# A change to a kernel

A Trainium2 kernel in raw Bass. Each change is traced through the code before it is run; then its result is given, and at the end why.

## The inputs

From the reference program:

~~~python
kernel_name = 'mk_perceiver_d2_seqx_r8_659c73'
~~~

The reference program's inputs, by name, type and shape:

~~~text
x: float32 [128, 32, 128]
ctx_1024: float32 [128, 257, 128]
L0_xattn_qkv_w: float32 [384, 128]
L0_xattn_kv_y_w: float32 [256, 128]
L0_xattn_proj_w: float32 [128, 128]
L0_xattn_proj_b: float32 [128]
L0_xattn_q_norm_w: float32 [8]
L0_xattn_k_norm_w: float32 [8]
L0_attn_Wq: float32 [128, 128]
L0_attn_bq: float32 [128]
L0_attn_Wk: float32 [128, 128]
L0_attn_bk: float32 [128]
L0_attn_Wv: float32 [128, 128]
L0_attn_bv: float32 [128]
L0_attn_Wp: float32 [128, 128]
L0_attn_bp: float32 [128]
L0_attn_lambda_q1: float32 [8, 1, 8]
L0_attn_lambda_k1: float32 [8, 1, 8]
L0_attn_lambda_q2: float32 [8, 1, 8]
L0_attn_lambda_k2: float32 [8, 1, 8]
L0_ffn_gate_w: float32 [64, 128]
L0_ffn_w_gate: float32 [64, 96, 128]
L0_ffn_w_up: float32 [64, 96, 128]
L0_ffn_w_down: float32 [64, 128, 96]
L1_xattn_W_qa: float32 [8, 128, 128]
L1_xattn_b_qa: float32 [8, 128]
L1_xattn_W_ka: float32 [8, 128, 128]
L1_xattn_b_ka: float32 [8, 128]
L1_xattn_W_va: float32 [8, 128, 128]
L1_xattn_b_va: float32 [8, 128]
L1_xattn_W_qt: float32 [8, 128, 128]
L1_xattn_b_qt: float32 [8, 128]
L1_xattn_W_kt: float32 [8, 128, 128]
L1_xattn_b_kt: float32 [8, 128]
L1_xattn_W_vt: float32 [8, 128, 128]
L1_xattn_b_vt: float32 [8, 128]
L1_xattn_W_o: float32 [8, 128, 128]
L1_xattn_b_o: float32 [8, 128]
L1_xattn_W_ffn: float32 [8, 128, 128]
L1_xattn_b_ffn: float32 [8, 128]
L1_xattn_gamma: float32 [8, 128]
L1_xattn_beta: float32 [8, 128]
L1_xattn_gating_factor: float32 [8]
L1_attn_Wq: float32 [128, 128]
L1_attn_bq: float32 [128]
L1_attn_Wk: float32 [128, 128]
L1_attn_bk: float32 [128]
L1_attn_Wv: float32 [128, 128]
L1_attn_bv: float32 [128]
L1_attn_Wo: float32 [128, 128]
L1_attn_bo: float32 [128]
L1_ffn_ln1_g: float32 [128]
L1_ffn_ln1_b: float32 [128]
L1_ffn_w_qkv: float32 [128, 384]
L1_ffn_b_qkv: float32 [384]
L1_ffn_w_o: float32 [128, 128]
L1_ffn_b_o: float32 [128]
L1_ffn_ln2_g: float32 [128]
L1_ffn_ln2_b: float32 [128]
L1_ffn_gate_w: float32 [128, 8]
L1_ffn_gate_b: float32 [8]
L1_ffn_W1: float32 [8, 128, 512]
L1_ffn_b1: float32 [8, 512]
L1_ffn_W2: float32 [8, 512, 128]
L1_ffn_b2: float32 [8, 128]
~~~

## The kernel

This version passes the check below. Parts that the changes do not touch are left out, as marked.

~~~python
import concourse.bass as bass
from concourse import mybir
from contextlib import ExitStack
from concourse.alu_op_type import AluOpType as ALU
FP32 = mybir.dt.float32
FP32R = mybir.dt.float32r
ACT = mybir.ActivationFunctionType
AX = mybir.AxisListType
P = 128
B, N, D = 128, 32, 128
M = 257
BT = P // N
TILES = B // BT
SLOTS = 4
MANY = 8
WIDE = 512
LN_EPS, RMS_EPS = 1e-5, 1e-6
SQUARES = ["x_q", "x_k", "x_v", "c_k", "c_v", "x_o",
# ... lines 19 to 21 left out
           "m_q", "m_k", "m_v", "m_o"]
COLS = ["x_qn", "x_kn", "a_bq", "a_bk",
        "y_bqa", "y_bqas", "y_bqt", "y_bqts", "y_bka", "y_bkas", "y_bkt", "y_bkts", "y_gamma", "y_beta",
# ... lines 25 to 31 stand in the diff
        if k == name:
            return at, w
        at += w
    raise KeyError(name)
def load_four(nc, eng, row, at, top):
    return nc.values_load_multi_w_load_instructions(row[:, at:at + 4], engines=(eng,), min_val=0, max_val=top,
                                                     skip_runtime_bounds_check_because="the table is clamped when it is made")[1]
class Signal:
    def __init__(self, sem, per=1, first=0):
        self.sem, self.per, self.first = sem, per, first
    def upto(self, tile, n=None):
        return tile * self.per + (self.per if n is None else n) + self.first
    def given(self, tile, n=None):
        value = self.upto(tile, n)
        return not isinstance(value, int) or value > 0
def bc(ap, shape):
    return ap.broadcast_to(list(shape))
def copy(pool, out, in_, one):
    for _ in in_.shape[2:]:
        one = one.unsqueeze(1)
    return pool.tensor_tensor(out, in_, bc(one, in_.shape), ALU.mult)
def signals(nc, prefix, names):
    out = {}
    for item in names.split():
        name, *more = item.split(":")
        out[name] = Signal(nc.alloc_semaphore(name=f"{prefix}_{name}"), *map(int, more))
    return out
def release(nc, *groups):
    nc.clear_and_free_semaphores([signal.sem for group in groups for signal in group])
    nc.all_engine_barrier()
# ... lines 62 to 71 left out
def moments(dve, S, buf, slots, i, src, n="", after=None, each=True):
# ... lines 73 to 79 left out
            dve.wait_ge(S["done"].sem, S["done"].upto(t - len(slots)))
# ... lines 81 to 83 left out
    for s, t in slots:
        ins = dve.bn_aggr(mean[:, s, :], stats[:, s, :])
    ins.then_inc(S["mean" + n].sem, 1)
def normalize(dve, S, buf, slots, i, src, dst, n=""):
    _, mean, rstd = buf
# ... lines 89 to 91 left out
                          ALU.mult).then_inc(S["normed" + n].sem, 1)
def self_attention(nc, sh, prefix, cfg):
    x, W, cols, rows = sh["x"], sh["W"], sh["cols"], sh["rows"]
    ident, own4, quad = sh["ident"], sh["own4"], sh["quad"]
# ... lines 96 to 105 left out
    def row(k):
        return rows[:, ROWS.index(cfg[k]), :]
    twice = cfg.get("twice")
    S = signals(nc, prefix, "stats mean log rstd normed stats2 mean2 log2 rstd2 normed2 xT_turned xT qk_made q k "
                "kbd q_zeroed v_made vbd scored maxed shifted p inv p_turned pT mixed scaled biased o "
                "o_turned oT projected with_bias done:1:4")
    r = cfg.get("route")
    if r:
# ... lines 114 to 116 left out
        E, TOP, RK = r.E, r.TOP, P + r.E
    with ExitStack() as ctx:
        def sb(name, *shape):
            return ctx.enter_context(nc.sbuf_tensor(f"{prefix}_{name}", [P, SLOTS, *shape], FP32))
# ... lines 121 to 123 left out
        xn, xT = sb("xn", D), sb("xT", D)
# ... lines 125 to 131 left out
        if r:
            def rb(name, *shape):
                return ctx.enter_context(nc.sbuf_tensor(f"{prefix}r_{name}", [P, SLOTS, *shape], FP32))
# ... lines 135 to 144 left out
        ps = ctx.enter_context(nc.psum_tensor(f"{prefix}_ps", [P, SLOTS, 2, WIDE], FP32))
        block = ctx.enter_context(nc.Block())
# ... lines 147 to 164 left out
        if r:
            @block.sync
            def _(sp):
# ... lines 168 to 173 stand in the diff
                slots, _, _ = pair_of(j)
                for s, t in slots:
                    pe.wait_ge(R["normed"].sem, R["normed"].upto(t))
                    if j + 2 < STEPS:
                        pe.wait_ge(S["vbd"].sem, S["vbd"].upto(t + SLOTS))
# ... lines 179 to 184 left out
                    pe.wait_ge(R["xT"].sem, R["xT"].upto(t))
# ... lines 186 to 202 left out
                    pe.wait_ge(S["normed"].sem, S["normed"].upto(t))
                    pe.transpose(ps[:, s, 0, 0:P], xn[:, s, :], ident).then_inc(S["xT_turned"].sem, 1)
            def queries_and_keys(slots):
                for s, t in slots:
                    pe.wait_ge(S["xT"].sem, S["xT"].upto(t))
# ... lines 208 to 212 left out
            def values(slots):
                for s, t in slots:
                    for b in range(BT):
                        for h in range(HG):
                            mm = pe.matmul(ps[h * N:(h + 1) * N, s, 0, b * D:(b + 1) * D],
                                           xT[:, s, b * N:(b + 1) * N], w("v"), start=True, stop=True)
                    mm.then_inc(S["v_made"].sem, 1)
# ... lines 220 to 305 left out
                    act.wait_ge(S["xT_turned"].sem, S["xT_turned"].upto(t))
# ... lines 307 to 310 left out
                        act.activation(xT[:, s, :], ps[:, s, 0, 0:P], ACT.Copy).then_inc(S["xT"].sem, 1)
# ... lines 312 to 320 left out
                        act.activation(r_xT[:, s, :], ps[:, s, 0, 0:P], ACT.Copy).then_inc(R["xT"].sem, 1)
                    else:
                        act.activation(r_xT[:, s, :], ps[:, s, 0, 0:P], ACT.Identity, bias=r.bias, scale=r.scale)\
                            .then_inc(R["xT"].sem, 1)
# ... lines 325 to 395 left out
        def _(pool):
# ... lines 397 to 408 left out
                                       ALU.add).then_inc(S["done"].sem, 1)
# ... lines 410 to 412 left out
            def step(j, place, prev=True, more=True):
                if prev:
                    residual(slots_of(j - 1, 1 - place))
                keys(slots_of(j + 1, 1 - place))
            def finish():
                residual(slots_of(STEPS - 2, 0))
# ... lines 419 to 428 stand in the diff
        def _(dve):
            if cfg.get("lambda"):
                lam = ctx.enter_context(nc.sbuf_tensor(f"{prefix}_lam", [P, 1], FP32))
# ... lines 432 to 435 left out
            dve.sem_inc(S["done"].sem, SLOTS)
            acc = sh["acc"]
# ... lines 438 to 449 left out
            def values(slots):
                for s, t in slots:
                    dve.wait_ge(S["v_made"].sem, S["v_made"].upto(t))
                    v = ps[:, s, 0, :].rearrange("p (b h d) -> p b h d", b=BT, h=H)
                    dve.tensor_tensor(vbd[:, s, :, :, 0:HD], v, bc(quad.unsqueeze(1).unsqueeze(3), (P, BT, H, HD)),
                                      ALU.mult).then_inc(S["vbd"].sem, 1)
# ... lines 456 to 489 left out
                    dve.wait_ge(S["done"].sem, S["done"].upto(t - SLOTS))
# ... lines 491 to 495 left out
                    dve.wait_ge(S["done"].sem, S["done"].upto(t))
# ... lines 497 to 528 left out
                    ins = dve.tensor_tensor(r.bases[:, t, :], ps[:, s, 0, RK:RK + E], sh["region"][:, 0:E], ALU.add)
# ... lines 530 to 575 left out
                    .then_inc(R["share"].sem, 1)
                dve.wait_ge(R["share"].sem, R["share"].upto(j))
# ... lines 578 to 580 left out
                    dve.tensor_tensor(res[:, t, :], res[:, t, :], y1[:, s, :], ALU.add).then_inc(S["done"].sem, 1)
            def start():
                if r:
                    dve.tensor_copy(r.upper[:, :], sh["upper"])
# ... lines 585 to 643 left out
    step = Signal(nc.alloc_semaphore(name="lambda_step"))
# ... lines 645 to 664 left out
    x, W, cols, rows = sh["x"], sh["W"], sh["cols"], sh["rows"]
    ident, quad, pick, batch, same8 = sh["ident"], sh["quad"], sh["pick"], sh["batch"], sh["same8"]
# ... lines 667 to 678 left out
    S = signals(nc, "x", f"k_made:{BT} k_squared:{BT} kss:{BT} k_log:{BT} k_root:{BT} k:{BT} v_made:{BT} v:{BT} "
                f"kx_in:{BT} scored:{BT} maxed:{UN} exped:{UN} kept:{UN} turned:{UN} pT:{UN} mixed:{BT} "
                "stats mean log rstd normed xT_turned xT qk_made qk_squared qk_kept qkss qk_log qk_root qkn own_q "
                "q_wide own_made own_kept vx px_turned pxT mixed_all inv maskinv last_scaled spread spread_last masked halved "
                "summed o_made o_parts oT projected with_bias done")
    ctx_in = [Signal(nc.alloc_semaphore(name=f"x_ctx_in{s}"), 16) for s in range(2)]
    with ExitStack() as ctx:
        def sb(name, *shape):
            return ctx.enter_context(nc.sbuf_tensor(f"x_{name}", [P, *shape], FP32))
# ... lines 688 to 691 left out
        xn, xT = sb("xn", D), sb("xT", D)
# ... lines 693 to 706 left out
        ps_x = ctx.enter_context(nc.psum_tensor("x_ps_x", [P, WIDE], FP32))
        ps_y = ctx.enter_context(nc.psum_tensor("x_ps_y", [P, WIDE], FP32))
        block = ctx.enter_context(nc.Block())
# ... lines 710 to 725 left out
            def load(t, s):
                if S["v_made"].given(t - 2):
                    sp.wait_ge(S["v_made"].sem, S["v_made"].upto(t - 2))
                sp.dma_start(ctxT[:, s, :, :], d["ctx"][:, bass.ds(t * BT, BT), :]).then_inc(ctx_in[s].sem, 16)
# ... lines 730 to 807 left out
            def values(t, s, b):
                pe.wait_ge(S["k_log"].sem, S["k_log"].upto(t, b + 1))
                for c in range(MC):
                    mm = pe.matmul(ps_y[:, c * D:(c + 1) * D], ctxT[:, s, b, c * P:(c + 1) * P], w("c_v"),
                                   start=True, stop=True)
                mm.then_inc(S["v_made"].sem, 1)
# ... lines 814 to 819 left out
                pe.wait_ge(S["normed"].sem, S["normed"].upto(t))
                pe.transpose(ps_x[:, 0:P], xn[:, :], ident).then_inc(S["xT_turned"].sem, 1)
            def own_qk(t):
                pe.wait_ge(S["xT"].sem, S["xT"].upto(t))
# ... lines 824 to 944 left out
                act.wait_ge(S["xT_turned"].sem, S["xT_turned"].upto(t))
                act.activation(xT[:, :], ps_x[:, 0:P], ACT.Copy).then_inc(S["xT"].sem, 1)
# ... lines 947 to 1011 left out
                copy(pool, pl[:, s, 2 * p:2 * p + 2, b:b + 1], prob[:, p, :, ML:M], sh["one"]).then_inc(S["kept"].sem, 1)
# ... lines 1013 to 1077 left out
                    .then_inc(S["done"].sem, 1)
# ... lines 1079 to 1155 left out
                    dve.wait_ge(S["normed"].sem, S["normed"].upto(t - 1))
# ... lines 1157 to 1163 left out
                    dve.wait_ge(S["xT_turned"].sem, S["xT_turned"].upto(t - 1))
                dst = xn[:, :] if isinstance(t, int) else xn[:, :].unsqueeze(1)
                dve.tensor_scalar(dst, tile_of(x, t), mean[:, 0:1], rstd[:, :], ALU.subtract, ALU.mult)\
                    .then_inc(S["normed"].sem, 1)
# ... lines 1168 to 1250 left out
    x, W, cols, rows = sh["x"], sh["W"], sh["cols"], sh["rows"]
    ident, quad, pick, acc = sh["ident"], sh["quad"], sh["pick"], sh["acc"]
# ... lines 1253 to 1261 left out
    S = signals(nc, "y", f"ka_made:{BT} kt_made:{BT} ka_parts:{BT} kt_parts:{BT} ka:{BT} kt:{BT} v_made:{BT} v:{BT} "
                f"scored:{UN} maxed:{UN} exped:{UN} kept:{UN} turned:{UN} pT:{UN} mixed:{UN} "
                "stats mean log rstd normed z_kept xT_turned xT q_made q_parts qa qt wide_a wide_t last_made "
                "vl_biased vl pl_turned plT mixed_all inv maskinv masked o_made oT projected with_bias done "
                "last_zeroed last_kept row_masks:3 w_rounded ctx_rounded:4 ctx_split:4 rope_in gate_in gate_exped gate:4 "
                "weighed summed gathered")
    rows_in = [Signal(nc.alloc_semaphore(name=f"y_rows_in{s}"), 16 * TOP1) for s in range(2)]
    ctx_in = [Signal(nc.alloc_semaphore(name=f"y_ctx_in{s}"), 16) for s in range(2)]
    with ExitStack() as ctx:
        def sb(name, *shape, p=P, dt=FP32):
            return ctx.enter_context(nc.sbuf_tensor(f"y_{name}", [p, *shape], dt))
# ... lines 1273 to 1284 left out
        xn, xT = sb("xn", D), sb("xT", D)
# ... lines 1286 to 1295 left out
        picked, weighed, summed = sb("picked", 2, TOP1 * D), sb("weighed", TOP1, D), sb("summed", D)
        idy, w8, ys = sh["idy"], sh["w8"], d["ys"]
# ... lines 1298 to 1300 left out
        ps_x = ctx.enter_context(nc.psum_tensor("y_ps_x", [P, WIDE], FP32))
        ps_y = ctx.enter_context(nc.psum_tensor("y_ps_y", [P, WIDE], FP32))
        block = ctx.enter_context(nc.Block())
# ... lines 1304 to 1315 left out
            def load(t, s):
                if S["v_made"].given(t - 2):
                    sp.wait_ge(S["v_made"].sem, S["v_made"].upto(t - 2))
                sp.dma_start(ctxT[:, s, :, :], d["ctx"][:, bass.ds(t * BT, BT), :]).then_inc(ctx_in[s].sem, 16)
# ... lines 1320 to 1400 left out
            def values(t, s, j):
                pe.wait_ge(S["kt_parts"].sem, S["kt_parts"].upto(t, j + 1))
                for c in range(MC):
                    mm = products(pe, ps_x[:, c * 2 * D:(c + 1) * 2 * D], ctx_parts(s, j, c * P, (c + 1) * P),
                                  w_parts("y_va", "y_vt"))
                mm.then_inc(S["v_made"].sem, 1)
# ... lines 1407 to 1895 left out
def feed_forward(nc, sh):
    x, acc, W, cols, rows = sh["x"], sh["acc"], sh["W"], sh["cols"], sh["rows"]
    g, b = COLS.index("y_gamma"), COLS.index("y_beta")
    S = signals(nc, "z", "stats mean log rstd normed turned xT made biased relued done:1:8")
    with ExitStack() as ctx:
        def sb(name, *shape):
            return ctx.enter_context(nc.sbuf_tensor(f"z_{name}", [P, MANY, *shape], FP32))
        stats, mean, rstd, logv = sb("stats", 6), sb("mean", 2), sb("rstd", 1), sb("logv", 1)
        xn, xT, y1, y2 = sb("xn", D), sb("xT", D), sb("y1", D), sb("y2", D)
        ps = ctx.enter_context(nc.psum_tensor("z_ps", [P, MANY, WIDE], FP32))
        block = ctx.enter_context(nc.Block())
        @block.tensor
        def _(pe):
            with pe.Fori(0, TILES // MANY) as i:
                slots = [(s, i * MANY + s) for s in range(MANY)]
                for s, t in slots:
                    pe.wait_ge(S["normed"].sem, S["normed"].upto(t))
                    pe.transpose(ps[:, s, 0:P], xn[:, s, :], sh["ident"]).then_inc(S["turned"].sem, 1)
                for s, t in slots:
                    pe.wait_ge(S["xT"].sem, S["xT"].upto(t))
                    pe.matmul(ps[:, s, P:2 * P], xT[:, s, :], W[:, SQUARES.index("y_f"), :], start=True, stop=True)\
                        .then_inc(S["made"].sem, 1)
# ... lines 1918 to 1931 left out
        def _(pool):
            with pool.Fori(0, TILES // MANY) as i:
                for s in range(MANY):
                    t = i * MANY + s
                    pool.wait_ge(S["relued"].sem, S["relued"].upto(t))
                    pool.tensor_tensor(x[:, bass.ds(t, 1), :], x[:, bass.ds(t, 1), :], y2[:, s:s + 1, :], ALU.add)\
                        .then_inc(S["done"].sem, 1)
        @block.vector
        def _(dve):
            dve.sem_inc(S["done"].sem, MANY)
            with dve.Fori(0, TILES // MANY) as i:
                slots = [(s, i * MANY + s) for s in range(MANY)]
                moments(dve, S, (stats, mean, rstd), slots, i, lambda s, t: acc[:, t, :])
                normalize(dve, S, (stats, mean, rstd), slots, i, lambda s, t: acc[:, t, :], lambda s, t: xn[:, s, :])
                for s, t in slots:
                    dve.wait_ge(S["made"].sem, S["made"].upto(t))
                    dve.tensor_tensor(y1[:, s, :], ps[:, s, P:2 * P], rows[:, ROWS.index("y_bf"), :], ALU.add)\
                        .then_inc(S["biased"].sem, 1)
    release(nc, S.values())
E1, F1, TOP1 = 64, 96, 8
E2, F2, TOP2 = 8, 512, 2
GROUP = 4
GROUPS = TILES // GROUP
LOWEST = -3e38
REGION = B * N + P
BLOCK = P
BLOCKS, BLOCKS2 = 320, 72
# ... lines 1959 to 1964 stand in the diff
            return ctx.enter_context(nc.sbuf_tensor(f"{prefix}_{name}", [p, *shape], dt))
        BF = mybir.dt.bfloat16
        self.prefix, self.E, self.TOP, self.BLOCKS, self.LATE, self.xs = prefix, E, TOP, BLOCKS, LATE, xs
# ... lines 1968 to 1974 stand in the diff
        self.masks, self.bases = sb("masks", TILES, E, dt=BF), sb("bases", TILES, E)
# ... lines 1976 to 1986 stand in the diff
    zeroed = [Signal(nc.alloc_semaphore(name=f"{prefix}_zeroed{q}"), 16) for q in range(2)]
    FIRST = E * 3 // 4
    step = Signal(nc.alloc_semaphore(name=f"{prefix}_step"))
    with ExitStack() as ctx:
        def sb(name, *shape, dt=FP32, p=P):
            return ctx.enter_context(nc.sbuf_tensor(f"{prefix}_{name}", [p, *shape], dt))
        BF = mybir.dt.bfloat16
        cnt, cmp, nb, nb_bf = sb("cnt", 1, p=E), sb("cmp", STARTS, p=E), sb("nb", 1, p=E), sb("nb_bf", P, dt=BF, p=E)
# ... lines 1995 to 2001 stand in the diff
        def _(pe):
            pe.matmul(ps[0:E, 0, 0:1], r.carry_bf[:, :], r.ones[:, 0:1], start=True, stop=True)
            pe.matmul(ps[0:1, 4, 0:E], r.ones[:, 0:1], r.carry_bf[:, :], start=True, stop=True)\
                .then_inc(S["counted"].sem, 1)
            pe.wait_ge(S["blocks"].sem, S["blocks"].upto(0))
            pe.matmul(ps[0:E, 1, 0:1], r.upper[0:E, 0:E], nb_bf[:, 0:1], start=True, stop=True)
            pe.matmul(ps[:, 5, 0:E], nb_bf[:, :], r.upper[0:E, 0:E], start=True, stop=True).then_inc(S["first"].sem, 1)
            pe.wait_ge(S["ends"].sem, S["ends"].upto(0))
            pe.matmul(ps[0:1, 2, 0:BLOCKS], r.ones[0:E, 0:1], ind[:, :], start=True, stop=True)
            pe.matmul(ps[0:1, 3, 0:BLOCKS], nb_bf[:, 0:1], ind[:, :], start=True, stop=True).then_inc(S["started"].sem, 1)
        @block.sync
        def _(sp):
            sp.wait_ge(S["zeros"].sem, S["zeros"].upto(0))
            sp.wait_ge(S["tails"].sem, S["tails"].upto(0))
# ... lines 2016 to 2022 stand in the diff
            act.wait_ge(S["zeros"].sem, S["zeros"].upto(0))
            act.wait_ge(S["tails"].sem, S["tails"].upto(0))
            for e in range(FIRST, E):
                at = act.value_load(tails[0:1, e:e + 1], min_val=e * REGION, max_val=e * REGION + B * N)
                act.dma_start(xs[bass.ds(at, BLOCK), :], zeros[:, :]).then_inc(zeroed[1].sem, 16)
# ... lines 2028 to 2037 stand in the diff
            dve.scalar_tensor_tensor(tails[:, :], ps[0:1, 4, 0:E], -1.0, sh["region"][0:1, 0:E], ALU.add, ALU.add)\
                .then_inc(S["tails"].sem, 1)
# ... lines 2040 to 2049 left out
            dve.tensor_scalar(ind[:, :], sh["blocks"][0:E, 0:BLOCKS], last[:, 0:1], None, ALU.is_ge).then_inc(S["ends"].sem, 1)
            dve.wait_ge(S["started"].sem, S["started"].upto(0))
            dve.tensor_scalar(line[:, 0, :], ps[0:1, 2, 0:BLOCKS], float(REGION), None, ALU.mult)
            dve.tensor_scalar(line[:, 1, :], ps[0:1, 2, 0:BLOCKS], float(E - 1), None, ALU.min)
            dve.tensor_scalar(line[:, 2, :], ps[0:1, 2, 0:BLOCKS], float(E), None, ALU.is_lt)
            dve.tensor_tensor(line[:, 3, :], sh["blocks"][0:1, 0:BLOCKS], ps[0:1, 3, 0:BLOCKS], ALU.subtract).then_inc(step.sem, 1)
            dve.wait_ge(step.sem, step.upto(3))
# ... lines 2057 to 2064 stand in the diff
            dve.tensor_tensor(vals[:, :, :], r.bases[:, :, :], bc(shift[:, :].unsqueeze(1), (P, TILES, E)), ALU.add)\
                .then_inc(step.sem, 1)
            dve.wait_ge(step.sem, step.upto(6))
            dve.tensor_tensor(vals[:, :, :], vals[:, :, :], r.masks[:, :, :], ALU.mult).then_inc(step.sem, 1)
            dve.wait_ge(step.sem, step.upto(7))
            for t in range(TILES):
                ins = dve.max(tops[:, t, :], vals[:, t, :])
            ins.then_inc(step.sem, 1)
# ... lines 2073 to 2079 stand in the diff
            return ctx.enter_context(nc.sbuf_tensor(f"f_{name}", [p, *shape], dt))
        x, ident = sh["x"], sh["ident"]
        weights, tab = sb("weights", E1, 2 * F1 + D), r.tab
        xs, ys = d["xs"], d["ys"]
        held = Signal(nc.alloc_semaphore(name="f_weights_in"), 16)
        place_blocks(nc, sh, r, lambda act: act.dma_start(weights[:, :, :], d["w_one"]).then_inc(held.sem, 16))
        S = signals(nc, "fe", "xT_turned xT up_made silu hid h_turned hT down_made y_kept")
        x_in = [Signal(nc.alloc_semaphore(name=f"fe_x_in{s}"), 32) for s in range(RING)]
        y_out = [Signal(nc.alloc_semaphore(name=f"fe_y_out{s}"), 16) for s in range(RING)]
        with ExitStack() as inner:
            def sbi(name, *shape):
                return inner.enter_context(nc.sbuf_tensor(f"fe_{name}", [P, *shape], FP32))
            xg, yk = sbi("xg", RING, 2, D), sbi("yk", RING, 2, D)
            xT, hT = sbi("xT", 2, 2 * P), sbi("hT", 2, 2 * P)
            act_g, hid = sbi("act", 2, 2, F1), sbi("hid", 2, 2, F1)
            ps_x = inner.enter_context(nc.psum_tensor("fe_ps_x", [P, 2, WIDE], FP32))
# ... lines 2096 to 2102 left out
            def _(sp):
                at = {}
                def load(j):
                    s = j % RING
                    if j >= RING:
                        sp.wait_ge(S["xT_turned"].sem, S["xT_turned"].upto(j - RING))
                    if j % 2 == 0:
                        at[j], at[j + 1] = (lambda v: (v[0:2], v[2:4]))(
                            load_four(nc, mybir.EngineType.SP, tab[0:1, 0, :], 2 * j, E1 * REGION - BLOCK))
                    for c in range(2):
                        sp.dma_start(xg[:, s, c, :], xs[bass.ds(at[j][c], BLOCK), :]).then_inc(x_in[s].sem, 16)
                for j in range(PAIRS):
                    load(j)
# ... lines 2116 to 2168 left out
            def _(act):
# ... lines 2170 to 2182 left out
                def store(j):
                    s = j % RING
                    act.wait_ge(S["y_kept"].sem, S["y_kept"].upto(j))
                    act.dma_start(ys[j * 2 * BLOCK:(j + 1) * 2 * BLOCK, :].rearrange("(c p) d -> p c d", p=P),
                                  yk[:, s, :, :]).then_inc(y_out[s].sem, 16)
# ... lines 2188 to 2199 left out
            def _(dve):
# ... lines 2201 to 2213 left out
                def keep_y(j):
# ... lines 2215 to 2218 left out
                    dve.tensor_copy(yk[:, s, :, :], halves(ps_y, b, D)).then_inc(S["y_kept"].sem, 1)
                for j in range(-3, PAIRS):
                    if j + 3 < PAIRS:
                        keep_xT(j + 3)
                    if 0 <= j + 2 < PAIRS:
                        hidden(j + 2)
# ... lines 2225 to 2230 stand in the diff
    xs, ys = d["xs2"], d["ys2"]
# ... lines 2232 to 2253 stand in the diff
            block = inner.enter_context(nc.Block())
            @block.sync
            def _(sp):
                for j in range(BLOCKS2):
# ... lines 2258 to 2265 stand in the diff
                expert = {}
                def find(j):
                    expert[j // 4] = load_four(nc, mybir.EngineType.PE, tab[0:1, 1, :], j, E2 - 1)
                def turn_x(j):
                    b, s = j % 2, j % RING
# ... lines 2271 to 2277 stand in the diff
                    if j >= 2:
                        pe.wait_ge(S["up_kept"].sem, S["up_kept"].upto(j - 2))
                    pe.matmul(ps_u[:, b, :], xT[:, b, :], w1[:, bass.ds(expert[j // 4][j % 4], 1), :], start=True, stop=True)\
                        .then_inc(S["up_made"].sem, 1)
# ... lines 2282 to 2311 left out
            def _(act):
# ... lines 2313 to 2320 left out
                def relu(j):
                    b = j % 2
                    act.wait_ge(S["h_turned"].sem, S["h_turned"].upto(j))
                    if j >= 2:
# ... lines 2325 to 2350 stand in the diff
                        expert[j // 4] = load_four(nc, mybir.EngineType.DVE, tab[0:1, 1, :], j, E2 - 1)
                    dve.wait_ge(S["up_made"].sem, S["up_made"].upto(j))
                    if j >= 2:
                        dve.wait_ge(S["h_turned"].sem, S["h_turned"].upto(j - 2))
# ... lines 2355 to 2357 left out
                def keep_y(j):
                    b, s = j % 2, j % RING
                    dve.wait_ge(S["down_made"].sem, S["down_made"].upto(j))
                    if j >= RING:
                        dve.wait_ge(y_out[s].sem, y_out[s].upto(j // RING - 1))
                    dve.tensor_tensor(yk[:, s:s + 1, :], ps_y[:, b:b + 1, 0:D], b2[:, bass.ds(expert[j // 4][j % 4], 1), :], ALU.add)\
                        .then_inc(S["y_kept"].sem, 1)
                dve.wait_ge(held.sem, held.upto(0))
                for j in range(-2, BLOCKS2):
# ... lines 2367 to 2402 stand in the diff
                    sp.dma_start(table[:, n * RUN:(n + 1) * RUN, :], acc[:, n * RUN:(n + 1) * RUN, :])\
                        .then_inc(stored.sem, 16)
                sp.wait_ge(stored.sem, stored.upto(TILES // RUN - 1))
# ... lines 2406 to 2411 left out
def perceiver(nc, d, out, phases="xafybme"):
    with ExitStack() as ctx:
        def sb(name, shape):
            return ctx.enter_context(nc.sbuf_tensor(name, shape, FP32))
        sh = {}
        x = sb("x", [P, TILES, D])
        W = sb("W", [P, len(SQUARES), D])
        cols = sb("cols", [P, len(COLS)])
        rows = sb("rows", [P, len(ROWS), D])
        consts = sb("consts", [P, sum(CONSTS.values())])
        lam_in, lam_prod, lam_sum = sb("lam_in", [P, 256]), sb("lam_prod", [P, 128]), sb("lam_sum", [P, 32])
        sh.update(x=x, W=W, cols=cols, rows=rows, lam_in=lam_in[:, :], lam_prod=lam_prod[:, :],
                  lam_sum=lam_sum[:, :], acc=sb("acc", [P, TILES, D]), w8=sb("w8", [P, TILES, TOP1]),
                  idy=ctx.enter_context(nc.sbuf_tensor("idy", [P, TILES, TOP1], mybir.dt.uint32)))
        sh["lambda_capped"] = Signal(nc.alloc_semaphore(name="lambda_capped"))
        sh["lambda_exped"] = Signal(nc.alloc_semaphore(name="lambda_exped"))
        for k in CONSTS:
            at, n = const_offset(k)
# ... lines 2430 to 2442 left out
            def _(sp):
                sp.dma_start(x[:, :, :], d["x"].rearrange("(t p) d -> p t d", p=P)).then_inc(loaded, 16)
                sp.dma_start(W[:, 0:first, :], d["squares"][:, 0:first, :]).then_inc(loaded, 16)
                sp.dma_start(cols[:, :], d["cols"]).then_inc(loaded, 16)
                sp.dma_start(consts[:, :], d["consts"]).then_inc(loaded, 16)
                sp.dma_start(rows[:, 0:1, :], d["rows"][0:1, :].partition_broadcast(P)).then_inc(loaded, 16)
                sp.wait_ge(loaded, 80)
            @block.vector
            def _(dve):
                dve.memset(eps[:, 0:1], LN_EPS)
                dve.memset(eps[:, 1:2], RMS_EPS)
            @block.scalar
            def _(act):
                act.preload_act_table_set("natural_log_exp_and_others")
        if "x" in phases:
            cross_attention_one(nc, sh, d)
        with ExitStack() as routed:
            r = Routing(nc, routed, sh, d, "f", E1, TOP1, BLOCKS, 4, d["xs"], sh["acc"], d["gate_one"], None,
                        share=sh["w8"], idy=sh["idy"])
# ... lines 2462 to 2466 left out
        if "b" in phases:
            self_attention(nc, sh, "b", B_CFG)
        with ExitStack() as routed:
# ... lines 2470 to 2475 stand in the diff
    return w.reshape((w.shape[0] // 2, 2) + w.shape[1:])[:, ::-1].reshape(w.shape)
def _constants():
    import numpy as np
    p = np.arange(P)
    c = {
# ... lines 2481 to 2490 left out
        "one": np.ones((P, 1)),
        "upper": p[:, None] < p[None, :],
        "region": np.tile(np.arange(E1) * REGION + 1, (P, 1)),
# ... lines 2494 to 2499 stand in the diff
    inv = 1.0 / 10000.0 ** (np.arange(0, hd, 2, dtype=np.float32) / np.float32(hd))
    angle = np.arange(M, dtype=np.float32)[None, :] * inv.astype(np.float32)[p % hd % 8][:, None]
    sign = np.where(p % 2 == 0, -1.0, 1.0)[:, None]
    rope = np.stack([np.cos(angle), np.sin(angle) * sign], axis=1).astype(np.float32)
    return np.concatenate([c[k].astype(np.float32) for k in CONSTS], axis=1), rope
def _layout(i):
# ... lines 2506 to 2529 left out
    row = {"x_bo": i["L0_xattn_proj_b"], "a_bv": i["L0_attn_bv"], "a_bo": i["L0_attn_bp"],
# ... lines 2531 to 2549 left out
def kernel(**inputs):
    import concourse.bacc as _bacc
    from concourse.bass_utils import run_bass_kernel_spmd as _run
    nc = _bacc.Bacc("TRN2", target_bir_lowering=False, num_devices=1)
    arrays = _layout(inputs)
# ... lines 2555 to 2562 stand in the diff
    r = _run(nc, [{k + "_dram": v for k, v in arrays.items()}], core_ids=[0])
    return r.results[0]["out"].reshape(B, N, D)
~~~

## The check

Each version is built for the chip and then run in the instruction-level simulator with its race detector on. The run must end, and the outputs must be finite and agree with the reference within bounds. A version can fail by a data race, a semaphore race, a deadlock, NaN or inf, wrong values, a read of memory that it has not written, or a refusal by the build. The simulator fills memory that was never written with NaN and refuses most reads of bytes that still belong to an earlier tile. The race detector takes semaphore waits and drains, with what follows from them, as order. Queue order serves between TensorE's matmuls and transposes, except in the row-tile case below; on another engine it does not order a compute instruction's write after an earlier compute instruction's read, whatever the distance. It also counts as data races, when nothing orders them, two engines on one PSUM bank and 32-partition quadrant, reads included; two matmuls from different row tiles of one tiling mode into one bank and quadrant; and two Pool instructions in which different Q7 cores both read or both write the same 16 partitions, the cores being counted from each operand's start partition. A wait on an engine's compute instruction covers its earlier compute instructions. Most reads of SBUF or PSUM bytes last written under another tensor's name are refused, padding included.

## Change 1, to the kernel above

~~~diff
--- before.py
+++ after.py
@@ -25,7 +25,7 @@
         "b_bq", "b_bk", "m_bq", "m_bk", "m_g1", "m_b1", "m_g2", "m_b2"]
 ROWS = ["x_bo", "a_bv", "a_bo", "y_bva", "y_bvt", "y_bo", "y_bf", "b_bv", "b_bo", "m_bv", "m_bo"]
 CONSTS = {"ident": 128, "same8": 128, "head8": 16, "head16": 8, "head8s": 16, "head16q": 4, "quad": 16, "own4": 4, "own4s": 4,
-          "pick": 32, "batch": 4, "iota": 8, "one": 1, "upper": 128, "region": 64, "starts": 32, "blocks": 320}
+          "pick": 32, "batch": 4, "iota": 8, "one": 1, "upper": 128, "region": 64, "starts": 32, "blocks": 320, "places": 136}
 def const_offset(name):
     at = 0
     for k, w in CONSTS.items():
@@ -168,6 +168,8 @@
                 sp.dma_start(r.gate_w[:, :], r.gate_w_from).then_inc(R["gate_in"].sem, 16)
                 if not r.first:
                     sp.dma_start(r.gate_b[:, :], r.gate_b_from.partition_broadcast(P)).then_inc(R["gate_in"].sem, 16)
+                if r.load:
+                    r.load(sp)
         @block.tensor
         def _(pe):
             def route_logits(j):
@@ -419,10 +421,11 @@
                 residual(slots_of(STEPS - 1, 1))
             if r:
                 pool.memset(qT[:, :, :, :], 0.0).then_inc(S["q_zeroed"].sem, 1)
+                r.number(pool, sh)
                 for j in range(STEPS - r.LATE):
                     pool.wait_ge(R["slots"].sem, R["slots"].upto(j))
                     for t in (j * PAIR, j * PAIR + 1):
-                        r.scatter(pool, t)
+                        r.scatter(pool, t, sh)
                 return
             run(pool, start, step, finish)
         @block.vector
@@ -1959,6 +1962,7 @@
 PAIRS = BLOCKS // 2
 STARTS = B * N // BLOCK
 RING = 8
+LONG = D + 4
 class Routing:
     def __init__(self, nc, ctx, sh, d, prefix, E, TOP, BLOCKS, LATE, xs, normed, gate_w, gate_b, share=None, idy=None, scale=None, bias=None):
         def sb(name, *shape, dt=FP32, p=P):
@@ -1968,7 +1972,12 @@
         self.first, self.scale, self.bias = scale is None, scale, bias
         self.gate_w_from, self.gate_b_from = gate_w, gate_b
         self.gate_w, self.gate_b = sb("gate_w", E), sb("gate_b", E)
-        self.normed = sb("rows", TILES, D) if normed is None else normed
+        self.normed, self.copies, self.width = normed, None, D
+        if normed is None:
+            rows, self.copies, self.width = sb("rows", TILES, LONG), sb("copies", SLOTS, LONG), LONG
+            self.rows, self.normed = rows, rows[:, :, 0:D]
+            self.copied = Signal(nc.alloc_semaphore(name=f"{prefix}_copied"))
+            self.sent = [Signal(nc.alloc_semaphore(name=f"{prefix}_sent{c}"), 16) for c in range(SLOTS)]
         self.idx = sb("idx", TILES, 8, dt=mybir.dt.uint32)
         self.idy = sb("idy", TILES, 8, dt=mybir.dt.uint32) if idy is None else idy
         self.share = sb("share", TILES, TOP) if share is None else share
@@ -1976,11 +1985,35 @@
         self.carry, self.carry_bf = sb("carry", E), sb("carry_bf", E, dt=BF)
         self.upper, self.ones = sb("upper", P, dt=BF), sb("ones", P, dt=BF)
         self.tab = sb("tab", 2, BLOCKS, dt=mybir.dt.int32, p=1)
+        self.weights, self.load = None, None
         self.scattered = Signal(nc.alloc_semaphore(name=f"{prefix}_scattered"), 16)
-    def scatter(self, pool, t):
-        for k in range(self.TOP):
+    def number(self, pool, sh):
+        if self.copies is not None:
+            copy(pool, self.rows[:, :, D:LONG], bc(sh["places"][:, 0:TILES].unsqueeze(2), (P, TILES, LONG - D)), sh["one"])
+    def scatter(self, pool, t, sh):
+        def send(k, row, done):
             pool.indirect_dma_start(out=self.xs, out_offset=bass.IndirectOffsetOnAxis(ap=self.idx[:, t, k:k + 1], axis=0),
-                                    in_=self.normed[:, t, :], in_offset=None).then_inc(self.scattered.sem, 16)
+                                    in_=row, in_offset=None).then_inc(done.sem, 16)
+        if self.copies is None:
+            for k in range(self.TOP):
+                send(k, self.normed[:, t, :], self.scattered)
+            return
+        c = t % SLOTS
+        if t >= SLOTS:
+            pool.wait_ge(self.sent[c].sem, self.sent[c].upto(t // SLOTS - 1))
+        copy(pool, self.copies[:, c:c + 1, 0:D], self.normed[:, t:t + 1, :], sh["one"])
+        copy(pool, self.copies[:, c:c + 1, D:LONG], bc(sh["places"][:, TILES + t:TILES + t + 1].unsqueeze(2), (P, 1, LONG - D)),
+             sh["one"]).then_inc(self.copied.sem, 1)
+        pool.wait_ge(self.copied.sem, self.copied.upto(t))
+        send(0, self.rows[:, t, :], self.scattered)
+        send(1, self.copies[:, c, :], self.sent[c])
+    def all_sent(self, pool):
+        if self.copies is None:
+            pool.wait_ge(self.scattered.sem, self.scattered.upto(TILES * self.TOP - 1))
+            return
+        pool.wait_ge(self.scattered.sem, self.scattered.upto(TILES - 1))
+        for c in range(SLOTS):
+            pool.wait_ge(self.sent[c].sem, self.sent[c].upto(TILES // SLOTS - 1))
 def place_blocks(nc, sh, r, load):
     prefix, E, TOP, BLOCKS, xs, tab, idy = r.prefix, r.E, r.TOP, r.BLOCKS, r.xs, r.tab, r.idy
     S = signals(nc, prefix, "zeros tails counted cmp blocks first ends started table")
@@ -1995,7 +2028,7 @@
         shift, vals, tops = sb("shift", E), sb("vals", TILES, E), sb("tops", TILES, 8)
         last, ind = sb("last", 1, p=E), sb("ind", BLOCKS, dt=BF, p=E)
         line = sb("line", 4, BLOCKS, p=1)
-        tails, zeros = sb("tails", E, dt=mybir.dt.int32, p=1), sb("zeros", D)
+        tails, zeros = sb("tails", E, dt=mybir.dt.int32, p=1), sb("zeros", r.width)
         ps = ctx.enter_context(nc.psum_tensor(f"{prefix}_ps", [P, MANY, WIDE], FP32))
         block = ctx.enter_context(nc.Block())
         @block.tensor
@@ -2016,7 +2049,9 @@
             for e in range(FIRST):
                 at = sp.value_load(tails[0:1, e:e + 1], min_val=e * REGION, max_val=e * REGION + B * N)
                 sp.dma_start(xs[bass.ds(at, BLOCK), :], zeros[:, :]).then_inc(zeroed[0].sem, 16)
-            sp.wait_ge(zeroed[0].sem, zeroed[0].upto(FIRST - 1))
+            if r.copies is not None:
+                sp.dma_start(xs[E * REGION:E * REGION + BLOCK, :], zeros[:, :]).then_inc(zeroed[0].sem, 16)
+            sp.wait_ge(zeroed[0].sem, zeroed[0].upto(FIRST if r.copies is not None else FIRST - 1))
         @block.scalar
         def _(act):
             load(act)
@@ -2028,10 +2063,13 @@
             act.wait_ge(zeroed[1].sem, zeroed[1].upto(E - FIRST - 1))
         @block.gpsimd
         def _(pool):
-            pool.memset(zeros[:, :], 0.0).then_inc(S["zeros"].sem, 1)
+            ins = pool.memset(zeros[:, 0:D], 0.0)
+            if r.copies is not None:
+                ins = pool.memset(zeros[:, D:LONG], float(2 ** 20))
+            ins.then_inc(S["zeros"].sem, 1)
             for t in range(TILES - 2 * r.LATE, TILES):
-                r.scatter(pool, t)
-            pool.wait_ge(r.scattered.sem, r.scattered.upto(TILES * TOP - 1))
+                r.scatter(pool, t, sh)
+            r.all_sent(pool)
         @block.vector
         def _(dve):
             dve.wait_ge(S["counted"].sem, S["counted"].upto(0))
@@ -2057,8 +2095,15 @@
             dve.scalar_tensor_tensor(line[:, 0, :], line[:, 3, :], float(BLOCK), line[:, 0, :], ALU.mult, ALU.add)\
                 .then_inc(step.sem, 1)
             dve.wait_ge(step.sem, step.upto(4))
+            dve.tensor_copy(tab[:, 1, :], line[:, 1, :])
+            if r.copies is not None:
+                dve.scalar_tensor_tensor(line[:, 3, :], line[:, 0, :], float(-E * REGION), line[:, 2, :], ALU.add, ALU.mult)\
+                    .then_inc(step.sem, 1)
+                dve.wait_ge(step.sem, step.upto(5))
+                dve.tensor_scalar(tab[:, 0, :], line[:, 3, :], float(E * REGION), None, ALU.add).then_inc(S["table"].sem, 1)
+                dve.wait_ge(S["table"].sem, S["table"].upto(0))
+                return
             dve.tensor_tensor(tab[:, 0, :], line[:, 0, :], line[:, 2, :], ALU.mult)
-            dve.tensor_copy(tab[:, 1, :], line[:, 1, :])
             dve.scalar_tensor_tensor(shift[:, :], ps[:, 5, 0:E], float(BLOCK), sh["region"][:, 0:E], ALU.mult, ALU.subtract)\
                 .then_inc(step.sem, 1)
             dve.wait_ge(step.sem, step.upto(5))
@@ -2073,7 +2118,7 @@
             dve.wait_ge(step.sem, step.upto(8))
             dve.tensor_copy(idy[:, :, :], tops[:, :, :]).then_inc(S["table"].sem, 1)
             dve.wait_ge(S["table"].sem, S["table"].upto(0))
-    release(nc, S.values(), zeroed, [r.scattered, step])
+    release(nc, S.values(), zeroed, [r.scattered, step], [r.copied, *r.sent] if r.copies is not None else [])
 def experts_one(nc, sh, d, r):
     with ExitStack() as ctx:
         def sb(name, *shape, dt=FP32, p=P):
@@ -2225,6 +2270,17 @@
                     if j >= 0:
                         keep_y(j)
         release(nc, S.values(), x_in, y_out, [held])
+def expert_weights(nc, ctx, d, r):
+    def sb(name, *shape):
+        return ctx.enter_context(nc.sbuf_tensor(f"g_{name}", [P, *shape], FP32))
+    w1, w2, b1, b2 = sb("w1", E2, F2), sb("w2", E2, F2 // P, D), sb("b1", E2, F2), sb("b2", E2, D)
+    held = Signal(nc.alloc_semaphore(name="g_weights_in"), 64)
+    def load(sp):
+        sp.dma_start(w1[:, :, :], d["w1"]).then_inc(held.sem, 16)
+        sp.dma_start(w2[:, :, :, :], d["w2"]).then_inc(held.sem, 16)
+        sp.dma_start(b1[:, :, :], d["b1"].partition_broadcast(P)).then_inc(held.sem, 16)
+        sp.dma_start(b2[:, :, :], d["b2"].partition_broadcast(P)).then_inc(held.sem, 16)
+    r.weights, r.load = (w1, w2, b1, b2, held), load
 def experts_two(nc, sh, d, out, r):
     K = F2 // P
     x, acc, ident, cols = sh["x"], sh["acc"], sh["ident"], sh["cols"]
@@ -2232,22 +2288,17 @@
     with ExitStack() as ctx:
         def sb(name, *shape, dt=FP32, p=P):
             return ctx.enter_context(nc.sbuf_tensor(f"g_{name}", [p, *shape], dt))
-        share, idy, tab = r.share, r.idy, r.tab
-        w1, w2, b1, b2 = sb("w1", E2, F2), sb("w2", E2, K, D), sb("b1", E2, F2), sb("b2", E2, D)
-        held = Signal(nc.alloc_semaphore(name="g_weights_in"), 64)
-        def load(act):
-            act.dma_start(w1[:, :, :], d["w1"]).then_inc(held.sem, 16)
-            act.dma_start(w2[:, :, :, :], d["w2"]).then_inc(held.sem, 16)
-            act.dma_start(b1[:, :, :], d["b1"].partition_broadcast(P)).then_inc(held.sem, 16)
-            act.dma_start(b2[:, :, :], d["b2"].partition_broadcast(P)).then_inc(held.sem, 16)
-        place_blocks(nc, sh, r, load)
-        S = signals(nc, "ge", "xT_turned xT up_made up_kept h_turned hid down_made y_kept")
+        share, tab = r.share, r.tab
+        w1, w2, b1, b2, held = r.weights
+        place_blocks(nc, sh, r, lambda act: None)
+        S = signals(nc, "ge", "xT_turned xT up_made up_kept h_turned hid down_made y_kept placed")
         x_in = [Signal(nc.alloc_semaphore(name=f"ge_x_in{s}"), 16) for s in range(RING)]
         y_out = [Signal(nc.alloc_semaphore(name=f"ge_y_out{s}"), 16) for s in range(RING)]
         with ExitStack() as inner:
             def sbi(name, *shape):
                 return inner.enter_context(nc.sbuf_tensor(f"ge_{name}", [P, *shape], FP32))
-            xg, yk = sbi("xg", RING, D), sbi("yk", RING, D)
+            xg, yk = sbi("xg", RING, LONG), sbi("yk", RING, D)
+            place = inner.enter_context(nc.sbuf_tensor("ge_place", [P, RING], mybir.dt.uint32))
             xT, up_s, hid = sbi("xT", 2, P), sbi("up", 2, K, P), sbi("hid", 2, K, P)
             ps_x, ps_u, ps_h, ps_y = (inner.enter_context(nc.psum_tensor(f"ge_ps_{n}", [P, 2, WIDE], FP32))
                                       for n in ("x", "u", "h", "y"))
@@ -2258,8 +2309,9 @@
                     s = j % RING
                     if j >= RING:
                         sp.wait_ge(S["xT_turned"].sem, S["xT_turned"].upto(j - RING))
+                        sp.wait_ge(S["placed"].sem, S["placed"].upto(j - RING))
                     if j % 4 == 0:
-                        at = load_four(nc, mybir.EngineType.SP, tab[0:1, 0, :], j, E2 * REGION - BLOCK)
+                        at = load_four(nc, mybir.EngineType.SP, tab[0:1, 0, :], j, E2 * REGION)
                     sp.dma_start(xg[:, s, :], xs[bass.ds(at[j % 4], BLOCK), :]).then_inc(x_in[s].sem, 16)
             @block.tensor
             def _(pe):
@@ -2271,7 +2323,7 @@
                     pe.wait_ge(x_in[s].sem, x_in[s].upto(j // RING))
                     if j >= 2:
                         pe.wait_ge(S["xT"].sem, S["xT"].upto(j - 2))
-                    pe.transpose(ps_x[:, b, 0:P], xg[:, s, :], ident).then_inc(S["xT_turned"].sem, 1)
+                    pe.transpose(ps_x[:, b, 0:P], xg[:, s, 0:D], ident).then_inc(S["xT_turned"].sem, 1)
                 def up(j):
                     b = j % 2
                     pe.wait_ge(S["xT"].sem, S["xT"].upto(j))
@@ -2325,26 +2377,32 @@
                         act.wait_ge(S["down_made"].sem, S["down_made"].upto(j - 2))
                     act.activation(hid[:, b, :, :], ps_h[:, b, :].rearrange("p (k n) -> p k n", k=K), ACT.Relu)\
                         .then_inc(S["hid"].sem, 1)
-                def store(j):
-                    s = j % RING
-                    act.wait_ge(S["y_kept"].sem, S["y_kept"].upto(j))
-                    act.dma_start(ys[j * BLOCK:(j + 1) * BLOCK, :], yk[:, s, :]).then_inc(y_out[s].sem, 16)
                 for j in range(-3, BLOCKS2):
                     if j + 3 < BLOCKS2:
                         keep_xT(j + 3)
                     if 0 <= j + 1 < BLOCKS2:
                         relu(j + 1)
-                    if j >= 1:
-                        store(j - 1)
-                store(BLOCKS2 - 1)
-                for s in range(RING):
-                    act.wait_ge(y_out[s].sem, y_out[s].upto(BLOCKS2 // RING - 1))
             @block.gpsimd
             def _(pool):
                 pool.tensor_tensor(acc[:, :, :], acc[:, :, :], x[:, :, :], ALU.add)
+                for j in range(BLOCKS2):
+                    s = j % RING
+                    pool.wait_ge(S["placed"].sem, S["placed"].upto(j))
+                    pool.wait_ge(S["y_kept"].sem, S["y_kept"].upto(j))
+                    pool.indirect_dma_start(out=ys, out_offset=bass.IndirectOffsetOnAxis(ap=place[:, s:s + 1], axis=0),
+                                            in_=yk[:, s, :], in_offset=None).then_inc(y_out[s].sem, 16)
+                for s in range(RING):
+                    pool.wait_ge(y_out[s].sem, y_out[s].upto(BLOCKS2 // RING - 1))
             @block.vector
             def _(dve):
                 expert = {}
+                def keep_place(j):
+                    s = j % RING
+                    dve.wait_ge(x_in[s].sem, x_in[s].upto(j // RING))
+                    if j >= RING:
+                        dve.wait_ge(y_out[s].sem, y_out[s].upto(j // RING - 1))
+                    dve.tensor_tensor(place[:, s:s + 1], xg[:, s, D:D + 1],
+                                      sh["places"][:, TOP2 * TILES + j:TOP2 * TILES + j + 1], ALU.min).then_inc(S["placed"].sem, 1)
                 def keep_up(j):
                     b = j % 2
                     if j % 4 == 0:
@@ -2367,36 +2425,38 @@
                     if j + 2 < BLOCKS2:
                         keep_up(j + 2)
                     if j >= 0:
+                        keep_place(j)
                         keep_y(j)
         release(nc, S.values(), x_in, y_out, [held])
         S = signals(nc, "gg", "halved added")
-        SLOT, RUN = 8, 4
-        rows_in = [Signal(nc.alloc_semaphore(name=f"gg_rows_in{s}"), 16 * TOP2) for s in range(SLOT)]
+        RUN = 4
+        rows_in = [Signal(nc.alloc_semaphore(name=f"gg_rows_in{k}"), 16) for k in range(TOP2)]
         stored = Signal(nc.alloc_semaphore(name="gg_stored"), 16)
-        picked = sb("picked", SLOT, TOP2, D)
+        picked = sb("picked", TOP2, TILES, D)
+        parts = ys[0:TOP2 * B * N, :].rearrange("(k t p) d -> p k t d", k=TOP2, p=P)
         with nc.Block() as block:
-            @block.gpsimd
-            def _(pool):
-                for t in range(TILES):
-                    s = t % SLOT
-                    if t >= SLOT:
-                        pool.wait_ge(S["added"].sem, S["added"].upto(t - SLOT))
-                    for k in range(TOP2):
-                        pool.indirect_dma_start(out=picked[:, s, k, :], out_offset=None, in_=ys,
-                                                in_offset=bass.IndirectOffsetOnAxis(ap=idy[:, t, k:k + 1], axis=0))\
-                            .then_inc(rows_in[s].sem, 16)
+            @block.scalar
+            def _(act):
+                for n in range(TILES // RUN):
+                    act.dma_start(picked[:, 1, n * RUN:(n + 1) * RUN, :], parts[:, 1, n * RUN:(n + 1) * RUN, :])\
+                        .then_inc(rows_in[1].sem, 16)
             @block.vector
             def _(dve):
                 for t in range(TILES):
-                    s = t % SLOT
-                    dve.wait_ge(rows_in[s].sem, rows_in[s].upto(t // SLOT))
-                    dve.scalar_tensor_tensor(acc[:, t, :], picked[:, s, 0, :], share[:, t, 0:1], acc[:, t, :], ALU.mult,
+                    if t % RUN == 0:
+                        dve.wait_ge(rows_in[0].sem, rows_in[0].upto(t // RUN))
+                    dve.scalar_tensor_tensor(acc[:, t, :], picked[:, 0, t, :], share[:, t, 0:1], acc[:, t, :], ALU.mult,
                                              ALU.add).then_inc(S["halved"].sem, 1)
+                    if t % RUN == 0:
+                        dve.wait_ge(rows_in[1].sem, rows_in[1].upto(t // RUN))
                     dve.wait_ge(S["halved"].sem, S["halved"].upto(t))
-                    dve.scalar_tensor_tensor(acc[:, t, :], picked[:, s, 1, :], share[:, t, 1:2], acc[:, t, :], ALU.mult,
+                    dve.scalar_tensor_tensor(acc[:, t, :], picked[:, 1, t, :], share[:, t, 1:2], acc[:, t, :], ALU.mult,
                                              ALU.add).then_inc(S["added"].sem, 1)
             @block.sync
             def _(sp):
+                for n in range(TILES // RUN):
+                    sp.dma_start(picked[:, 0, n * RUN:(n + 1) * RUN, :], parts[:, 0, n * RUN:(n + 1) * RUN, :])\
+                        .then_inc(rows_in[0].sem, 16)
                 table = out.rearrange("(t p) d -> p t d", p=P)
                 for n in range(TILES // RUN):
                     sp.wait_ge(S["added"].sem, S["added"].upto((n + 1) * RUN - 1))
@@ -2470,6 +2530,7 @@
             g, b = COLS.index("m_g2"), COLS.index("m_b2")
             r = Routing(nc, routed, sh, d, "g", E2, TOP2, BLOCKS2, 1, d["xs2"], None, d["gate_two"], d["gate_b"],
                         scale=cols[:, g:g + 1], bias=cols[:, b:b + 1])
+            expert_weights(nc, routed, d, r)
             self_attention(nc, sh, "m", dict(M_CFG, route=r))
             experts_two(nc, sh, d, out, r)
 def _swap(w):
@@ -2494,6 +2555,7 @@
         "starts": np.tile(np.arange(STARTS) * BLOCK, (P, 1)),
         "blocks": np.tile(np.arange(BLOCKS), (P, 1)),
         "iota": np.tile(np.arange(E2), (P, 1)),
+        "places": p[:, None] + P * np.arange(TOP2 * TILES + BLOCKS2)[None, :],
         "batch": p[:, None] // N == np.arange(BT)[None, :],
     }
     hd = 16
@@ -2555,8 +2617,8 @@
     d = {k: nc.dram_tensor(k + "_dram", v.shape, mybir.dt.from_np(v.dtype), kind="ExternalInput").ap()
          for k, v in arrays.items()}
     d["xs"] = nc.dram_tensor("f_xs", (E1 * REGION, D), FP32, kind="Internal").ap()
-    d["xs2"] = nc.dram_tensor("g_xs", (E2 * REGION, D), FP32, kind="Internal").ap()
-    d["ys2"] = nc.dram_tensor("g_ys", (BLOCKS2 * BLOCK, D), FP32, kind="Internal").ap()
+    d["xs2"] = nc.dram_tensor("g_xs", (E2 * REGION + BLOCK, LONG), FP32, kind="Internal").ap()
+    d["ys2"] = nc.dram_tensor("g_ys", (TOP2 * B * N + BLOCKS2 * BLOCK, D), FP32, kind="Internal").ap()
     d["ys"] = nc.dram_tensor("f_ys", (BLOCKS * BLOCK, D), FP32, kind="Internal").ap()
     out = nc.dram_tensor("out", (B * N, D), FP32, kind="ExternalOutput").ap()
     perceiver(nc, d, out)
~~~

### Trace

1. The hunks in order.
- CONSTS gains "places" with 136 columns.
- The route's SP block calls `r.load(sp)`.
- The route's Pool block calls `r.number` and passes `sh` to `r.scatter`.
- LONG = 132. `Routing` makes `rows` [TILES, 132], `copies` [4, 132], `copied` and `sent[0..3]`.
- `scatter` sends k=0 from `rows` and k=1 from `copies`; `all_sent` is new.
- `place_blocks`: `zeros` has `r.width` columns, one more zero block goes to row E*REGION, memset values change, the table is built another way with an early return, and `release` takes more semaphores.
- `expert_weights` holds w1, w2, b1, b2 and `held` from before the "m" attention.
- `experts_two`: `xg` is 132 wide, `place` and "placed" are new, Pool stores by indirect scatter, ACT's stores go.
- The final gather becomes plain loads into `picked` [2, 32, 128], from SP and ACT, on `rows_in[0]` and `rows_in[1]`.
- xs2 and ys2 change shape.

2. Constant width. TILES = 128/4 = 32, so TOP2*TILES + BLOCKS2 = 64 + 72 = 136, as declared. The one consts DMA loads it with the others. The largest value, 127 + 128*135 = 17407, is exact in fp32.

3. Is `copies` rewritten while a DMA reads it? At t=0..3 there is no wait and slots 0..3 are fresh. At t=4, c=0, `sent[0].upto(0)` = 16, which is the full count of tile 0's send. At t=31, c=3, the wait is `upto(6)` = 112, after seven sends, each gated by the previous one. Each `sent[c]` has one DMA in flight. The send itself follows `copied` ≥ t+1, which covers both copies and the earlier `number` write. `rows[:, t, 0:D]` is guarded by `R["slots"]` in the route; tiles 30 and 31 follow in the next block. DVE's columns 0..127 and Pool's 128..131 do not overlap. The operand ranks agree: [P,1,4] against `one` unsqueezed once and broadcast.

4. `scattered` now gets one increment per tile. It is waited on once, at `upto(31)` = 512, which is all 32 DMAs. `all_sent` waits for 128 on each `sent`, eight sends each. Every send is thus complete before `release`.

5. Zero blocks. For E=8, FIRST = 6: SP issues six DMAs and the new one, and waits for `upto(6)` = 112 = 7*16. Rows 33792..33919 fit in xs2's E2*REGION + 128 rows. The source is 132 wide like the destination, and both memsets precede the "zeros" increment. A tail block starts at the expert's count, so it does not touch scattered rows.

6. Table counts. The wait at `step.upto(4)` is 5. The new `scalar_tensor_tensor` makes 6, and the wait at `upto(5)` is 6. Then `tab[:, 0, :]` is written and "table" waited on. A live block gives (line0 - 33792)*1 + 33792 = line0; a dead one gives 33792, the block of 2^20 marks. `load_four`'s limit was raised to E2*REGION to match. The early return leaves only `idy`'s work undone, and `experts_two` no longer reads `idy`.

7. Weights. `held` has per=64 and four DMAs of 16, so `upto(0)` = 64 is the full count. The names g_w1 and so on now live from before attention until the routed stack closes. The weights take 52 KiB per partition; the attention's buffers are largely left out, so a total cannot be formed.

8. `keep_place`. At j=0 it waits `x_in[0]` ≥ 16, then writes `place[:, 0]`. At j=8 it also waits `y_out[0]` ≥ 16, so the scatter that read that offset column has finished. SP's load of j=8 waits `placed` ≥ 1 and `xT_turned` ≥ 1, so `xg` slot 0 is free. At j=71, s=7, the waits are 144 and 128. Real rows carry p + 128*(32k + t) < 8192; marked rows become 8192 + 128j + p, at most 17407, and ys2 has 8192 + 9216 = 17408 rows. No destination repeats.

9. Can the new Pool loop block? Pool needs placed(j) and y_kept(j). DVE at j needs x(j), y_out(j-8) and up_made(j+2); SP has loaded up to j+7 before needing placed(j). No cycle appears. ACT's removed stores took their `y_out` waits along, and Pool now does the closing waits at `upto(8)` = 144, nine scatters a slot.

10. Layout of the final read. `parts` maps row k*4096 + t*128 + p to [p, k, t], the numbering that `number` and `scatter` stored. Whether idx's k order equals share's rests on left-out lines; the old `idy` came from `dve.max` over masked bases.

11. The final loads' semaphores. Does each DVE wait name one DMA? ACT runs `for n in range(TILES // RUN)` with `.then_inc(rows_in[1].sem, 16)`: eight DMAs, no wait between them. SP does the same on `rows_in[0]`. DVE waits at t=0 for `upto(0)` = 16, at t=4 for 32, at t=16 for 80, at t=28 for 128.

12. By the Trainium skill's DMA page, a DMA's 16 is up to 16 separate +1 writes from engines that finish independently, and two DMAs in flight on one semaphore let a wait pass before the earlier one has landed. Completion is not FIFO per issuing engine. With n=0 and n=1 both in flight, 15 increments of n=0 and one of n=1 meet the wait for 16. DVE then reads `picked[:, 0, 0, :]` with one share still in flight.

13. Does anything order load n+1 after DVE's wait for load n? The old code had `rows_in[s]` per slot and `pool.wait_ge(S["added"]...)` before reuse, with one full count per use. The new loops have neither, and SP's waits on "added" stand after all eight loads. Only the wait for 128 is a full count; the seven before it can be met by different increments. This holds on both semaphores.

14. For comparison, `stored` is shared by several DMAs but waited on only at its final total, as are `zeroed`, `scattered` and `held`. Those do not have the fault.

15. Weighing. Scatter, marks, table and the expert loop close. The partial waits on `rows_in[0]` and `rows_in[1]` do not: the increments of eight unordered DMAs can meet one threshold. The resulting unordered read of `picked` is the same fault seen as data; the shared semaphore is likely to be named first. The forecast is a semaphore race in the last block, at DVE's first wait on `rows_in[0]`.

Verdict before the run: it fails with a semaphore race (chance of passing: 8 in 100).

### Result

The version failed with a semaphore race.

~~~text
SemaphoreRace: DVE (I-42184) waits for semaphore $115 gg_rows_in0 >= 16, which can be met by SP (I-42297) (incremented it to 16) and also by SP (I-42301) (incremented it to 80): on hardware the wait may pass after either.
~~~

## Trying a fix

Steps 11 to 13 found this: the message's wait for 16 on gg_rows_in0 is DVE's at t=0; SP's increment to 16 belongs to load n=0, the one to 80 to n=4. Each load gets its own semaphore, on ACT's side too, which keeps loads and sums overlapped.

~~~diff
--- before.py
+++ after.py
@@ -2431,5 +2431,5 @@
         S = signals(nc, "gg", "halved added")
         RUN = 4
-        rows_in = [Signal(nc.alloc_semaphore(name=f"gg_rows_in{k}"), 16) for k in range(TOP2)]
+        rows_in = [Signal(nc.alloc_semaphore(name=f"gg_rows_in{k}"), 16) for k in range(TOP2 * TILES // RUN)]
         stored = Signal(nc.alloc_semaphore(name="gg_stored"), 16)
         picked = sb("picked", TOP2, TILES, D)
@@ -2440,14 +2440,14 @@
                 for n in range(TILES // RUN):
                     act.dma_start(picked[:, 1, n * RUN:(n + 1) * RUN, :], parts[:, 1, n * RUN:(n + 1) * RUN, :])\
-                        .then_inc(rows_in[1].sem, 16)
+                        .then_inc(rows_in[TILES // RUN + n].sem, 16)
             @block.vector
             def _(dve):
                 for t in range(TILES):
                     if t % RUN == 0:
-                        dve.wait_ge(rows_in[0].sem, rows_in[0].upto(t // RUN))
+                        dve.wait_ge(rows_in[t // RUN].sem, rows_in[t // RUN].upto(0))
                     dve.scalar_tensor_tensor(acc[:, t, :], picked[:, 0, t, :], share[:, t, 0:1], acc[:, t, :], ALU.mult,
                                              ALU.add).then_inc(S["halved"].sem, 1)
                     if t % RUN == 0:
-                        dve.wait_ge(rows_in[1].sem, rows_in[1].upto(t // RUN))
+                        dve.wait_ge(rows_in[(TILES + t) // RUN].sem, rows_in[(TILES + t) // RUN].upto(0))
                     dve.wait_ge(S["halved"].sem, S["halved"].upto(t))
                     dve.scalar_tensor_tensor(acc[:, t, :], picked[:, 1, t, :], share[:, t, 1:2], acc[:, t, :], ALU.mult,
@@ -2457,5 +2457,5 @@
                 for n in range(TILES // RUN):
                     sp.dma_start(picked[:, 0, n * RUN:(n + 1) * RUN, :], parts[:, 0, n * RUN:(n + 1) * RUN, :])\
-                        .then_inc(rows_in[0].sem, 16)
+                        .then_inc(rows_in[n].sem, 16)
                 table = out.rearrange("(t p) d -> p t d", p=P)
                 for n in range(TILES // RUN):
~~~

Each of the 16 loads gets a semaphore that nothing else increments, and DVE waits for its full 16 before reading that run. Indices 0 to 7 serve SP and 8 to 15 serve ACT. The list stays flat, which the left-out release likely expects. Fourteen more semaphores should fit, since earlier groups are freed. A wrong value in the k order or a data race hidden by this stop remains possible, but less likely than a pass. Chance of passing: 88 in 100.

The patched version passed the check.

The pass confirms the race on `gg_rows_in0` is gone and that no other fault stops this check; the patched version was not run on a chip. It cures the fault: each DVE wait needs its one load's full count, no order is added, and all 16 loads may still be in flight together. It gives up 14 semaphores. The `rows_in[1]` half was not tested alone. The forecast's view of the left-out release was a guess.

## Why change 1 failed

The rule is in the message and in the Trainium skill's DMA page: DMA engines finish independently, so two DMAs in flight on one semaphore let a wait pass before the earlier has landed. Before the change, `16 * TOP2` per slot and the Pool wait on `S["added"]` kept one slot's pair in flight, waited on at its total. The page reports stale data on trn2 from the shared pattern, so a chip could multiply rows of `picked` that have not landed.

The trace in hindsight. Steps 11 to 13 decided it, and they hold. The message confirms the semaphore and the threshold that step 15 forecast.

Step 13 also named `rows_in[1]`; the message does not mention it, and the patched version removes that sharing with its own semaphore per load.

Step 7's space total and step 10's order of k rested on left-out lines. The repair leaves both untouched and the patched version passed, which settles them for this check.

To carry over. When a gather with one semaphore per slot is replaced by a run of plain loads issued without waits, check, for every wait, that each increment it does not count is ordered after the wait or after the increments that it counts. Where neither holds, as with the first seven waits on each of the two semaphores here, the threshold names no particular load.
